# A change to a kernel

A Trainium2 kernel in raw Bass. Each change is traced through the code before it is run; then its result is given, and at the end why.

## The inputs

From the reference program:

~~~python
kernel_name = 'mk_audio_tower_d1_tok_audfeat512_r4_f575de'
~~~

The reference program's inputs, by name, type and shape:

~~~text
x: float32 [64, 256, 128]
L0_tok_W: float32 [128, 640]
L0_tok_b: float32 [128]
L0_tok_gamma: float32 [128]
L0_tok_beta: float32 [128]
L0_attn_pos_emb: float32 [1, 511, 128]
L0_attn_Wq: float32 [128, 128]
L0_attn_bq: float32 [128]
L0_attn_Wk: float32 [128, 128]
L0_attn_bk: float32 [128]
L0_attn_Wv: float32 [128, 128]
L0_attn_bv: float32 [128]
L0_attn_Wp: float32 [128, 128]
L0_attn_bp: float32 [128]
L0_attn_Wo: float32 [128, 128]
L0_attn_bo: float32 [128]
L0_attn_pos_bias_u: float32 [8, 16]
L0_attn_pos_bias_v: float32 [8, 16]
L0_ffn_Wa: float32 [3, 160, 160]
L0_ffn_ba: float32 [3, 160]
L0_ffn_Ws: float32 [3, 160, 160]
L0_ffn_bs: float32 [3, 160]
~~~

## The kernel

This version passes the check below. Parts that the changes do not touch are left out, as marked.

~~~python
import concourse.bass as bass
from concourse import mybir
from concourse.alu_op_type import AluOpType as ALU
from contextlib import ExitStack
F32 = mybir.dt.float32
BF16 = mybir.dt.bfloat16
ACT = mybir.ActivationFunctionType
AX_X = mybir.AxisListType.X
PARTS = 128
QUERY_GROUPS, QUERY_SLOTS = (2, 0, 1, 0), (0, 1, 1, 2, 2, 3)
KEY_GROUPS, KEY_SLOTS = (0, 0, 1, 2), (0, 1, 2, 1, 2, 3)
GROUPS, SLOTS = len(QUERY_GROUPS), len(QUERY_SLOTS)
KEY_PART = tuple(KEY_GROUPS[g] for g in KEY_SLOTS)
# ... lines 14 to 17 left out
def dram(ap, offset, pattern):
    return bass.AP(tensor=ap.tensor, offset=offset, ap=pattern)
class Shapes:
    def __init__(self, x, conv_w, pos_emb, pos_bias_u):
        self.B, self.S, self.D = x.shape
        self.CONTEXT = conv_w.shape[1] // self.D
        self.T = self.S - self.CONTEXT + 1
        self.P = pos_emb.shape[1]
        self.H, self.DK = pos_bias_u.shape
        self.TT = self.T // 2
        self.QT = self.T // 4
        self.J0 = PARTS
# ... lines 30 to 35 stand in the diff
        assert self.D == PARTS and self.H * self.DK == self.D and self.T == 252 and self.B == 64
def build(nc, x, tok_w, tok_b, tok_gamma, tok_beta, pos_emb, wq, bq, wk, bk, wv, bv, wp, bp, wo, bo, bias_u, bias_v,
          out):
    s = Shapes(x, tok_w, pos_emb, bias_u)
    scratch = {
        "q": nc.dram_tensor("scratch_q", [GROUPS * PARTS, s.ROW], BF16, kind="Internal").ap(),
        "k": nc.dram_tensor("scratch_k", [GROUPS * PARTS, s.ROW], BF16, kind="Internal").ap(),
        "p": nc.dram_tensor("scratch_p", [s.H * s.PROWS, s.PW], BF16, kind="Internal").ap(),
        "v": nc.dram_tensor("scratch_v", [s.H * PARTS, s.B * 2 * s.VW], F32, kind="Internal").ap(),
        "h": nc.dram_tensor("scratch_h", [2 * s.TT, s.B * s.D], F32, kind="Internal").ap(),
        "o": nc.dram_tensor("scratch_o", [s.H * 2 * s.B // 16 * PARTS, 4 * s.TT], F32, kind="Internal").ap(),
    }
    with ExitStack() as ctx:
        ident = ctx.enter_context(nc.sbuf_tensor("ident", [PARTS, PARTS], F32))
        ones = ctx.enter_context(nc.sbuf_tensor("ones", [PARTS, PARTS], F32))
        eps = ctx.enter_context(nc.sbuf_tensor("eps", [PARTS, 1], F32))
        zeros = ctx.enter_context(nc.sbuf_tensor("zeros", [PARTS, 1], F32))
# ... lines 53 to 61 stand in the diff
    def sb(name, shape, dt=F32):
        return ctx.enter_context(nc.sbuf_tensor(name, shape, dt))
    def ps(name, shape=(PARTS, 512), dt=F32):
        return ctx.enter_context(nc.psum_tensor(name, list(shape), dt))
# ... lines 66 to 72 stand in the diff
    with ExitStack() as ctx:
        sb, ps, sem = opener(nc, ctx)
        w_in = sb("w_in", [PARTS, s.CONTEXT * s.D])
        w_t = sb("w_t", [PARTS, s.CONTEXT, PARTS])
        vec = sb("vec", [PARTS, 4])
        x_in = sb("x_in", [PARTS, U, 4 * s.D])
# ... lines 79 to 88 stand in the diff
        x_loaded = [sem(f"x_loaded{u}") for u in range(U)]
        w_transposed = sem("w_transposed")
        w_copied = sem("w_copied")
# ... lines 92 to 99 left out
        block = ctx.enter_context(nc.Block())
        @block.sync
        def _(sp):
            sp.dma_start(w_in[:, :], tok_w).then_inc(w_loaded, 16)
            for i, v in enumerate((tok_b, tok_gamma, tok_beta)):
                sp.dma_start(vec[:, i:i + 1], v.rearrange("(p a) -> p a", a=1)).then_inc(vec_loaded, 16)
            def step(k):
                for u in range(U):
                    n = U * k + u
                    wait(sp, x_transposed, n - U + 1)
                    sp.dma_start(x_in[:, u, :].rearrange("p (a c) -> p a c", a=4),
# ... lines 111 to 118 stand in the diff
            nc.gpsimd.memset(ones[:, :], 1.0).then_inc(const_set, 1)
            nc.gpsimd.memset(eps[:, :], EPS).then_inc(const_set, 1)
            nc.gpsimd.memset(zeros[:, :], 0.0).then_inc(const_set, 1)
# ... lines 122 to 127 stand in the diff
            pe.wait_ge(w_loaded, 16)
            for tap in range(s.CONTEXT):
                last = nc.tensor.matmul(w_p[tap // 4][:, PARTS * (tap % 4):PARTS * (tap % 4 + 1)],
                                        w_in[:, PARTS * tap:PARTS * (tap + 1)], ident[:, :], start=True, stop=True,
                                        is_transpose=True)
                if tap == 3 or tap == s.CONTEXT - 1:
                    last.then_inc(w_transposed, 1)
            def transpose_x(u, k):
# ... lines 136 to 138 left out
                for a in range(4):
                    last = nc.tensor.matmul(x_tp[u % 2][:, PARTS * a:PARTS * (a + 1)],
                                            x_in[:, u, PARTS * a:PARTS * (a + 1)], ident[:, :], start=True,
                                            stop=True, is_transpose=True)
                last.then_inc(x_transposed, 1)
            def convolve(u, n):
# ... lines 145 to 147 left out
                for tap in range(s.CONTEXT):
                    last = nc.tensor.matmul(y_p[u % 2][:, 0:NT], w_t[:, tap, :], src[:, :, tap:tap + s.T],
                                            start=(tap == 0), stop=(tap == s.CONTEXT - 1))
                last.then_inc(y_ready, 1)
            def step(k):
                for u in range(U):
                    transpose_x(u, k)
                    if not (isinstance(k, int) and k == 0 and u == 0):
# ... lines 156 to 162 stand in the diff
        def _(act):
            act.wait_ge(w_transposed, 2)
            nc.scalar.activation(w_t[:, 0:4, :].rearrange("p a c -> p (a c)"), w_p[0][:, :], ACT.Copy)\
              .then_inc(w_copied, 1)
            nc.scalar.activation(w_t[:, 4, :], w_p[1][:, 0:PARTS], ACT.Copy).then_inc(w_copied, 1)
            act.wait_ge(vec_loaded, 48)
            def copy_x(u, n):
                act.wait_ge(x_transposed, n + 1)
                wait(act, y_ready, n - 1)
                nc.scalar.activation(x_t[:, u % 2, :], x_tp[u % 2][:, :], ACT.Copy).then_inc(x_copied, 1)
            def copy_y(u, n):
                act.wait_ge(y_ready, n + 1)
                nc.scalar.activation(y[:, bass.ds(NT * n, NT)], y_p[u % 2][:, 0:NT], ACT.Identity,
                                     bias=vec[:, 0:1]).then_inc(y_copied, 1)
            def step(k):
                for u in range(U):
                    copy_x(u, U * k + u)
# ... lines 180 to 186 stand in the diff
            act.wait_ge(const_set, 4)
# ... lines 188 to 193 stand in the diff
                                   y[:, bass.ds(NT * n, NT)]).then_inc(stats_done, 1)
            dve.wait_ge(stats_done, s.PAIRS)
            nc.vector.bn_aggr(mv[:, 0:2], stats[:, :, :].rearrange("p a b -> p (a b)")).then_inc(moments_ready, 1)
# ... lines 197 to 199 left out
            dve.wait_ge(vec_loaded, 48)
            nc.vector.tensor_tensor(norm[:, 0:1], mv[:, 4:5], vec[:, 1:2], ALU.mult).then_inc(norm_step, 1)
            dve.wait_ge(norm_step, 2)
# ... lines 203 to 231 stand in the diff
        xn_t = sb("xn_t", [PARTS, 2, NT])
        stats = sb("stats2", [s.TT, U, 4, 6])
        mv = sb("mv2", [s.TT, U, 4, 2])
        std = sb("std", [s.TT, U, 4])
        rstd = sb("rstd", [s.TT, U, 4])
        q_f = sb("q_f", [PARTS, 2, NT])
        k_f = sb("k_f", [PARTS, 2, NT])
        q_parts = sb("q_parts", [PARTS, 2, 3, 2, GB * s.TT], BF16)
        k_parts = sb("k_parts", [PARTS, 2, 3, GB * s.T], BF16)
        v_sb = sb("v_sb", [PARTS, 2, s.H, GB, 2, s.VW])
        h_p = [ps(f"h_p{i}") for i in range(2)]
# ... lines 243 to 262 stand in the diff
        h_stored = [sem(f"h_stored{u}") for u in range(U)]
        stats_done = sem("stats_done2")
        moments_ready = sem("moments_ready2")
# ... lines 266 to 277 left out
        q_stored = sem("q_stored")
        kv_stored = sem("kv_stored")
        KV_STORES = GROUPS + 1
# ... lines 281 to 308 stand in the diff
                sp.dma_start(dram(scratch["h"], 2 * s.D * n,
                                  [[s.B * s.D, s.TT], [s.TT * s.B * s.D, 2], [1, 2 * s.D]]),
                             h_sb[:, u, :, :].rearrange("p (a b) c -> p a (b c)", a=2)).then_inc(h_stored[u], 16)
            def store_group(count):
                b0, slot = GB * (count - 1), bass.ds((count - 1) % 2, 1)
                sp.wait_ge(q_step, 4 * U * count)
                wait(sp, q_stored, 16 * 2 * GROUPS * count - 16 * 2 * GROUPS)
                for group, part in enumerate(QUERY_GROUPS):
                    for tile in range(2):
                        at = s.ROW * s.DK * group + s.B * s.TT * tile + b0 * s.TT
                        sp.dma_start(dram(scratch["q"], at,
                                          [[s.ROW * s.DK * GROUPS, s.H], [s.ROW, s.DK], [1, GB * s.TT]]),
                                     q_parts[:, slot, part, tile, :].rearrange("p s t -> p (s t)"))\
# ... lines 322 to 324 left out
                for group, part in enumerate(KEY_GROUPS):
                    sp.dma_start(dram(scratch["k"], s.ROW * s.DK * group + b0 * s.T,
                                      [[s.ROW * s.DK * GROUPS, s.H], [s.ROW, s.DK], [1, GB * s.T]]),
                                 k_parts[:, slot, part, :].rearrange("p s t -> p (s t)")).then_inc(kv_stored, 16)
                sp.wait_ge(v_copied, 2 * U * count)
                sp.dma_start(dram(scratch["v"], b0 * 2 * s.VW,
                                  [[s.B * 2 * s.VW, PARTS], [PARTS * s.B * 2 * s.VW, s.H], [1, GB * 2 * s.VW]]),
                             v_sb[:, slot, :, :, :, :].rearrange("p s h b j c -> p (s h) (b j c)"))\
                  .then_inc(kv_stored, 16)
            def step(k):
                for u in range(U):
                    store_h(u, k)
                if not (isinstance(k, int) and k < 2):
                    store_group(k)
            step(0)
            step(1)
            store_group(1)
# ... lines 342 to 366 stand in the diff
                left, zero = k_f[:, u % 2, :], zeros[:, :].to_broadcast([PARTS, NT])
                part = [k_parts[:, bass.ds(k % 2, 1), j, NT * u:NT * (u + 1)].rearrange("p s t -> p (s t)")
                        for j in range(3)]
                nc.gpsimd.tensor_tensor(left, left, part[0], ALU.subtract).then_inc(k_step, 1)
                pool.wait_ge(k_step, 3 * n + 1)
                nc.gpsimd.tensor_tensor(part[1], left, zero, ALU.add).then_inc(k_step, 1)
                pool.wait_ge(k_step, 3 * n + 2)
                nc.gpsimd.tensor_tensor(part[2], left, part[1], ALU.subtract).then_inc(k_step, 1)
            for u in range(U):
                cut_keys(u, 0)
            with pool.Fori(1, STEPS) as k:
                for u in range(U):
# ... lines 379 to 400 stand in the diff
                src = h_t[:, u % 2, :].rearrange("p (b a t) -> p a b t", b=2, a=2)
                for a in range(2):
                    for b in range(2):
                        c = PARTS * (2 * a + b)
                        last = nc.tensor.matmul(h_p[u % 2][0:s.TT, c:c + PARTS], src[:, a, b, :], ident[:, :],
                                                start=True, stop=True, is_transpose=True)
                last.then_inc(h_turned, 1)
            def turn_xn(u, n):
                pe.wait_ge(xn_ready, n + 1)
                wait(pe, xn_copied, n - 1)
                for a in range(2):
                    for b in range(2):
                        c = s.T * b + s.TT * a
                        last = nc.tensor.matmul(xn_p[u % 2][:, c:c + s.TT], xn[:, u % 2, 2 * a + b, :],
                                                ident[0:s.TT, 0:s.TT], start=True, stop=True, is_transpose=True)
                last.then_inc(xn_turned, 1)
            def project(u, n):
# ... lines 418 to 425 stand in the diff
                nc.tensor.matmul(bank[:, :], ones_bf[:, :], bv_stack[:, :], start=True, stop=False, skip_group_check=True)
                for b in range(2):
# ... lines 428 to 434 stand in the diff
                for u in range(U):
                    n = U * k + u
                    turn_h(u, n)
                    if not (isinstance(k, int) and n < 2):
                        turn_xn((u - 2) % U, n - 2)
                    if not (isinstance(k, int) and n < 3):
                        project((u - 3) % U, n - 3)
            step(0)
            with pe.Fori(1, STEPS) as k:
# ... lines 444 to 446 left out
            turn_xn(U - 1, s.PAIRS - 1)
            project(U - 2, s.PAIRS - 2)
# ... lines 449 to 460 stand in the diff
                                     scale=norm[:, 0:1]).then_inc(h_ready, 1)
            def copy_h(u, k):
# ... lines 463 to 466 left out
                nc.scalar.activation(h_sb[:, u, :, :].rearrange("p a c -> p (a c)"), h_p[u % 2][0:s.TT, :], ACT.Copy)\
                  .then_inc(h_copied, 1)
            def deviation(u, n):
                act.wait_ge(moments_ready, n + 1)
                nc.scalar.activation(std[:, u, :], mv[:, u, :, 1], ACT.Sqrt, bias=eps[0:s.TT, 0:1])\
                  .then_inc(std_ready, 1)
            def copy_xn(u, n):
                act.wait_ge(xn_turned, n + 1)
                wait(act, v_projected, n - 1)
                nc.scalar.activation(xn_t[:, u % 2, :], xn_p[u % 2][:, 0:NT], ACT.Copy).then_inc(xn_copied, 1)
            def copy_qkv(u, k):
# ... lines 478 to 496 stand in the diff
                                         .rearrange("p s h b d -> p (s h) b d"), src[0:keys, j, :, :, :], ACT.Copy)\
                      .then_inc(v_copied, 1)
            def step(k, last=False):
                for u in range(U):
                    n = U * k + u
                    if not (last and u == U - 1):
                        make_h((u + 1) % U, n + 1)
                    copy_h(u, k)
                    if not (isinstance(k, int) and n < 1):
                        deviation((u - 1) % U, n - 1)
                    if not (isinstance(k, int) and n < 2):
# ... lines 508 to 515 stand in the diff
            with act.Fori(3, STEPS - 1) as k:
                step(k)
            step(STEPS - 1, last=True)
            deviation(U - 1, s.PAIRS - 1)
            copy_xn(U - 2, s.PAIRS - 2)
            copy_qkv(U - 3, STEPS - 1)
            copy_xn(U - 1, s.PAIRS - 1)
            copy_qkv(U - 2, STEPS - 1)
# ... lines 524 to 554 stand in the diff
                    last = nc.vector.bn_stats(stats[:, u, a, :], h_sb[:, u, a, :])
                last.then_inc(stats_done, 1)
# ... lines 557 to 570 left out
            def cut_queries(u, k):
# ... lines 572 to 575 left out
                left = q_f[:, u % 2, :].rearrange("p (b a t) -> p b a t", b=2, a=2)
                part = [q_parts[:, bass.ds(k % 2, 1), j, :, 2 * s.TT * u:2 * s.TT * (u + 1)]
                        .rearrange("p s a (b t) -> p (s b) a t", b=2) for j in range(3)]
                nc.vector.tensor_copy(part[0], left).then_inc(q_step, 1)
                dve.wait_ge(q_step, 4 * n + 1)
                nc.vector.tensor_tensor(left, left, part[0], ALU.subtract).then_inc(q_step, 1)
                dve.wait_ge(q_step, 4 * n + 2)
                nc.vector.tensor_copy(part[1], left).then_inc(q_step, 1)
                dve.wait_ge(q_step, 4 * n + 3)
                nc.vector.tensor_tensor(part[2], left, part[1], ALU.subtract).then_inc(q_step, 1)
            def step(k):
                for u in range(U):
                    n = U * k + u
                    stats_of(u, n)
                    dve.wait_ge(stats_done, n + 1)
                    if isinstance(k, int) and n < 1:
                        moments(u)
                    else:
                        invert((u - 1) % U, n - 1)
                        moments(u)
                        normalise((u - 1) % U, n - 1)
                    if not (isinstance(k, int) and n < 4):
                        cut_queries(u, k - 1)
# ... lines 599 to 606 left out
def attend_block(nc, s, ident, scratch):
    UNITS = 2 * s.H
    ITERS = 4
# ... lines 610 to 630 left out
    with ExitStack() as ctx:
        sb, ps, sem = opener(nc, ctx)
# ... lines 633 to 652 left out
        pos_loaded = sem("pos_loaded3")
# ... lines 654 to 692 left out
        def _(sp):
# ... lines 694 to 711 left out
            def load_values(g, half):
# ... lines 713 to 715 left out
                sp.dma_start(v_in[:, half, :, :, :].rearrange("p b j c -> p (b j c)"),
                             dram(scratch["v"], head * PARTS * s.B * 2 * s.VW + b0 * 2 * s.VW,
                                  [[s.B * 2 * s.VW, PARTS], [1, HALF * 2 * s.VW]])).then_inc(v_loaded[half], 16)
            def store_o(g):
                sp.wait_ge(o_copied, g + 1)
                row = IB // 4 * s.TT
                sp.dma_start(dram(scratch["o"], g * PARTS * row, [[row, PARTS], [1, row]]),
                             o_sb[:, :, :].rearrange("p m t -> p (m t)")).then_inc(o_stored, 16)
            def load_first_queries(unit):
# ... lines 725 to 733 stand in the diff
                load_queries_keys(0, half)
                load_values(0, half)
# ... lines 736 to 740 left out
            def step(g, first=False, last=False):
                if not last:
                    load_position_scores(g + 1, 0)
                if not first:
                    load_values(g, 1)
                    store_o(g - 1)
                if not last:
                    load_position_scores(g + 1, 1)
                    load_queries_keys(g + 1, 0)
                    load_position_scores(g + 1, 2)
                    load_values(g + 1, 0)
                    load_position_scores(g + 1, 3)
                    load_queries_keys(g + 1, 1)
# ... lines 754 to 760 left out
        def _(pool):
            PART = s.B // ITERS
            def load_positions(i):
                wait(pool, pos_loaded, 16 * (i - WINDOWS))
                wait(pool, bd_ready, CHUNKS * (i - WINDOWS + 1))
                pool.dma_start(pos[:, bass.ds(i % WINDOWS, 1), :].rearrange("p a c -> p (a c)"), window_rows(i))\
                  .then_inc(pos_loaded, 16)
            def load_queries(i):
                wait(pool, q_all_loaded, 16 * (i - ITERS))
                wait(pool, bd_ready, CHUNKS * ITERS * (i // ITERS))
                unit, part = i // ITERS + 1, i % ITERS
# ... lines 772 to 783 left out
        def _(pe):
            pe.wait_ge(ones_placed, 32)
            pe.wait_ge(o_cleared, 1)
            def position_chunk(i, j, c):
                if c == 0:
                    wait(pe, q_all_loaded, 16 * (i - j % ITERS - ITERS))
                    wait(pe, pos_loaded, 16 * (i + 1 - WINDOWS))
# ... lines 791 to 793 left out
                unit, part = j // ITERS, (j // 2) % 2
# ... lines 795 to 801 left out
            def scores(g, p):
# ... lines 803 to 808 left out
                for i in range(2):
                    b, b4 = (2 * p + i) % HALF, (2 * p + i) % QUAD
                    bank, c = s_p[p % 2], s.T * i
# ... lines 812 to 844 left out
            def step(g, j, more, first=False):
                for p in range(NP):
                    scores(g, p)
                    for ahead, c in BESIDE[p]:
                        if ahead <= more:
                            position_chunk(g + ahead, (j + ahead) % CYCLE, c)
                    if not (first and p < 3):
                        back = 3 if p % 2 else 4
                        values(NP * g + p - back, g if p >= back else g - 1, (p - back) % NP, back - 3)
                    if not (first and p < 1):
                        turn_weights(NP * g + p - 1, (p - 1) % NP)
# ... lines 856 to 877 left out
        def _(act):
            def copy_chunk(i, j, c, g):
# ... lines 880 to 883 left out
                nc.scalar.activation(chunk_place(j, c), chunk_made(c), ACT.Copy).then_inc(bd_copied, 1)
            def exps(n, p):
                act.wait_ge(max_ready, n + 1)
                wait(act, e_turned, n - 1)
                for i in range(2):
                    nc.scalar.activation(e_sb[:, p % 2, i, 0:s.T], s_p[p % 2][0:s.TT, s.T * i:s.T * (i + 1)], ACT.Exp,
                                         bias=neg_max[:, p % 4, i:i + 1]).then_inc(exp_done, 1)
            def step(g, j, more):
                for p in range(NP):
                    for ahead, c in BESIDE[p]:
                        if ahead <= more:
                            copy_chunk(g + ahead, (j + ahead) % CYCLE, c, g)
                    exps(NP * g + p, p)
# ... lines 897 to 929 left out
            def step(g, first=False):
                for p in range(NP):
                    maxima(NP * g + p, p)
                    if p == 2 and not first:
                        copy_o(g - 1)
                    if not (first and p < 1):
                        copy_weights(NP * g + p - 1, g if p else g - 1, (p - 1) % NP)
# ... lines 937 to 949 left out
def finish_block(nc, s, wo, bo, ident, ones, eps, zeros, scratch, out):
    U = 4
    QUARTERS = 4
    STEPS = 2 * QUARTERS
    N = STEPS * U
    TILES = 4
    NT = TILES * s.TT
    with ExitStack() as ctx:
        sb, ps, sem = opener(nc, ctx)
# ... lines 959 to 962 left out
        ones_bf = sb("ones_bf4", [3, PARTS], BF16)
# ... lines 964 to 978 left out
        scale = sb("scale4", [s.TT, U, TILES])
        a_p = [ps(f"a_p{i}") for i in range(U)]
        inverse_p = [ps(f"inverse_p{i}") for i in range(U)]
        w_loaded = sem("w_loaded4")
# ... lines 983 to 988 left out
        setup = sem("setup4")
        bias_cut = sem("bias_cut4")
        bias_stacked = sem("bias_stacked4")
# ... lines 992 to 1005 left out
        def place_inverse(engine, half):
            for part in range(3):
                engine.wait_ge(inverse_cut, part + 1)
                engine.dma_start(inverse[s.H * part:s.H * (part + 1), :, 2 * NT * half:2 * NT * (half + 1)],
                                 inverse_parts[64 * half:64 * half + 64, part, :]).then_inc(inverse_placed, 16)
        block = ctx.enter_context(nc.Block())
        @block.sync
        def _(sp):
# ... lines 1014 to 1019 left out
            sp.dma_start(bo_row[0:1, :].rearrange("p (a c) -> p a c", a=TILES),
                         dram(bo, 0, [[s.D, 1], [0, TILES], [1, s.D]])).then_inc(w_loaded, 16)
            sp.dma_start(wo_sb[:, :], wo).then_inc(w_loaded, 16)
            def load(k, u):
                n = U * k + u
                wait(sp, o_normed, n - U + 1)
                sp.dma_start(o_in[:, u, :],
                             dram(scratch["o"], k * iteration + 32 * u * row,
                                  [[STEPS * iteration, s.H], [row, s.DK], [1, row]])).then_inc(o_loaded[u], 16)
                wait(sp, r_ready, n - U + 1)
                sp.dma_start(h_in[:, u, :].rearrange("p (m c) -> p m c", m=TILES),
                             dram(scratch["h"], (k // QUARTERS * s.TT * s.B + k % QUARTERS * 16 + u) * s.D,
                                  [[s.B * s.D, s.TT], [4 * s.D, TILES], [1, s.D]])).then_inc(h_loaded[u], 16)
# ... lines 1033 to 1035 left out
            for part in range(3):
                sp.dma_start(spread[s.H * part:s.H * (part + 1), :], spread_part[:, :]).then_inc(spread_placed, 16)
            sp.wait_ge(bias_cut, 1)
            for part in range(3):
                sp.dma_start(bo_stack[part:part + 1, :], bo_parts[0:1, part, :]).then_inc(bias_stacked, 16)
# ... lines 1041 to 1047 left out
        def _(pool):
            def add(k, u):
# ... lines 1050 to 1060 left out
        def _(pe):
            pe.wait_ge(w_loaded, 32)
            pe.wait_ge(bias_stacked, 48)
            pe.wait_ge(setup, 1)
# ... lines 1065 to 1070 left out
            def project(k, u):
# ... lines 1072 to 1074 left out
                bank = a_p[u]
# ... lines 1076 to 1081 left out
            def step(k, last=False):
                for u in range(U):
                    if not (last and u >= U - 2):
                        spread_inverse(k if u < 2 else k + 1, (u + 2) % U)
                    project(k, u)
# ... lines 1087 to 1093 left out
        def _(act):
# ... lines 1095 to 1098 left out
            def normed(n, u):
                act.wait_ge(coefficients_ready, n + 1)
                wait(act, out_ready, n - 1)
                for b in range(TILES):
                    last = nc.scalar.activation(z_sb[:, u, b, :], r_sb[:, u, b, :], ACT.Identity,
                                                bias=shift[:, u, b:b + 1], scale=scale[:, u, b:b + 1])
# ... lines 1105 to 1111 left out
            def step(k):
                for u in range(U):
                    n = U * k + u
                    deviation(n, u)
                    if not (isinstance(k, int) and u < 2):
                        normed(n - 2, (u - 2) % U)
                    if not (isinstance(k, int) and u < 3):
                        store(k if u >= 3 else k - 1, (u - 3) % U)
# ... lines 1120 to 1128 left out
            for u in range(U):
                act.wait_ge(out_stored[u], 16 * STEPS)
        @block.vector
        def _(dve):
            nc.vector.memset(ones_bf[:, :], 1.0).then_inc(setup, 1)
# ... lines 1134 to 1136 left out
            dve.wait_ge(w_loaded, 32)
            nc.vector.tensor_copy(bo_parts[:, 0, :], bo_row[:, :]).then_inc(setup, 1)
            dve.wait_ge(setup, 2)
            nc.vector.tensor_tensor(bo_row[:, :], bo_row[:, :], bo_parts[:, 0, :], ALU.subtract).then_inc(setup, 1)
            dve.wait_ge(setup, 3)
            nc.vector.tensor_copy(bo_parts[:, 1, :], bo_row[:, :]).then_inc(setup, 1)
            dve.wait_ge(setup, 4)
            nc.vector.tensor_tensor(bo_parts[:, 2, :], bo_row[:, :], bo_parts[:, 1, :], ALU.subtract)\
              .then_inc(bias_cut, 1)
# ... lines 1146 to 1150 left out
            nc.vector.tensor_tensor(sums[:, :], sums[:, :], inverse_parts[:, 0, :], ALU.subtract).then_inc(sums_step, 1)
# ... lines 1152 to 1163 left out
            def residual(k, u):
# ... lines 1165 to 1168 left out
                nc.vector.tensor_tensor(r_sb[:, u, :, :].rearrange("p b c -> p (b c)"), a_p[u][0:s.TT, :],
                                        h_in[:, u, :], ALU.add).then_inc(r_ready, 1)
# ... lines 1171 to 1178 left out
            def invert(n, u):
                dve.wait_ge(std_ready, n + 1)
                nc.vector.reciprocal(scale[:, u, :], std[:, u, :]).then_inc(scale_ready, 1)
            def shift_of(n, u):
                dve.wait_ge(scale_ready, n + 1)
                nc.vector.scalar_tensor_tensor(shift[:, u, :], mv[:, u, :, 0], -1.0, scale[:, u, :], ALU.mult,
                                               ALU.mult).then_inc(coefficients_ready, 1)
            def step(k, last=False):
                for u in range(U):
                    n = U * k + u
                    if not (last and u == U - 1):
                        divide(k if u < U - 1 else k + 1, (u + 1) % U)
                    residual(k, u)
                    dve.wait_ge(stats_done, n + 1)
                    if isinstance(k, int) and n < 1:
                        moments(u)
                    else:
                        invert(n - 1, (u - 1) % U)
                        moments(u)
                        shift_of(n - 1, (u - 1) % U)
# ... lines 1199 to 1225 left out
~~~

## The check

Each version is built for the chip and then run in the instruction-level simulator with its race detector on. The run must end, and the outputs must be finite and agree with the reference within bounds. A version can fail by a data race, a semaphore race, a deadlock, NaN or inf, wrong values, a read of memory that it has not written, or a refusal by the build. The simulator fills memory that was never written with NaN and refuses most reads of bytes that still belong to an earlier tile. The race detector takes semaphore waits and drains, with what follows from them, as order. Queue order serves between TensorE's matmuls and transposes, except in the row-tile case below; on another engine it does not order a compute instruction's write after an earlier compute instruction's read, whatever the distance. It also counts as data races, when nothing orders them, two engines on one PSUM bank and 32-partition quadrant, reads included; two matmuls from different row tiles of one tiling mode into one bank and quadrant; and two Pool instructions in which different Q7 cores both read or both write the same 16 partitions, the cores being counted from each operand's start partition. A wait on an engine's compute instruction covers its earlier compute instructions. Most reads of SBUF or PSUM bytes last written under another tensor's name are refused, padding included.

## Change 1, to the kernel above

~~~diff
--- before.py
+++ after.py
@@ -30,6 +30,7 @@
         self.J1 = self.T - PARTS
         self.PAIRS = self.B // 2
         self.ROW = self.B * self.T
+        self.SCALE = float(self.DK) ** -0.5
         self.VW = self.DK + 1
         self.PW = 512
         self.PROWS = SLOTS * self.DK + 3
@@ -53,9 +54,13 @@
         with ExitStack() as early:
             y = early.enter_context(nc.sbuf_tensor("y", [PARTS, s.ROW], F32))
             norm = early.enter_context(nc.sbuf_tensor("norm", [PARTS, 8], F32))
-            conv_block(nc, s, x, tok_w, tok_b, tok_gamma, tok_beta, ident, ones, eps, zeros, y, norm)
-            project_block(nc, s, pos_emb, wq, bq, wk, bk, wv, bv, wp, bp, bias_u, bias_v, ident, ones, eps, zeros, y, norm,
-                          scratch)
+            w_qkv = early.enter_context(nc.sbuf_tensor("w_qkv", [PARTS, 3, s.D], F32))
+            biases = early.enter_context(nc.sbuf_tensor("biases", [PARTS, 8], F32))
+            bv_stack = early.enter_context(nc.sbuf_tensor("bv_stack", [3, 4 * s.D], BF16))
+            ones_bf = early.enter_context(nc.sbuf_tensor("ones_bf", [3, PARTS], BF16))
+            conv_block(nc, s, x, tok_w, tok_b, tok_gamma, tok_beta, pos_emb, wq, bq, wk, bk, wv, bv, wp, bp, bias_u,
+                       bias_v, w_qkv, biases, bv_stack, ones_bf, ident, ones, eps, zeros, y, norm, scratch)
+            project_block(nc, s, w_qkv, biases, bv_stack, ones_bf, ident, eps, zeros, y, norm, scratch)
         attend_block(nc, s, ident, scratch)
         finish_block(nc, s, wo, bo, ident, ones, eps, zeros, scratch, out)
 def opener(nc, ctx):
@@ -66,7 +71,8 @@
     def sem(name):
         return ctx.enter_context(nc.semaphore(name))
     return sb, ps, sem
-def conv_block(nc, s, x, tok_w, tok_b, tok_gamma, tok_beta, ident, ones, eps, zeros, y, norm):
+def conv_block(nc, s, x, tok_w, tok_b, tok_gamma, tok_beta, pos_emb, wq, bq, wk, bk, wv, bv, wp, bp, bias_u, bias_v,
+               w_qkv, biases, bv_stack, ones_bf, ident, ones, eps, zeros, y, norm, scratch):
     U = 4
     STEPS = s.PAIRS // U
     NT = 2 * s.T
@@ -79,10 +85,38 @@
         x_t = sb("x_t", [PARTS, 2, 2 * s.S])
         stats = sb("stats", [PARTS, s.PAIRS, 6])
         mv = sb("mv", [PARTS, 5])
+        wp_sb = sb("wp_sb", [PARTS, s.D])
+        bv_row = sb("bv_row", [1, 4 * s.D])
+        bv_parts = sb("bv_parts", [1, 3, 4 * s.D], BF16)
+        pos_in = sb("pos_in", [PARTS, 4, s.D])
+        pos_t = sb("pos_t", [PARTS, s.PW])
+        pos_f = sb("pos_f", [PARTS, s.PW])
+        pos_r = sb("pos_r", [PARTS, s.PW])
+        pos_parts = sb("pos_parts", [PARTS, 3, s.PW], BF16)
+        head_mask = sb("head_mask", [PARTS, s.H])
+        vu_block = sb("vu_block", [PARTS, s.H])
+        c_f = sb("c_f", [s.H, s.PW])
+        c_parts = sb("c_parts", [s.H, 3, s.PW], BF16)
         x_tp = [ps(f"x_tp{i}") for i in range(2)]
         y_p = [ps(f"y_p{i}") for i in range(2)]
         w_p = [ps(f"w_p{i}") for i in range(2)]
+        pos_tp = ps("pos_tp")
+        pos_p = ps("pos_p")
         const_set = sem("const_set")
+        weights_loaded = sem("weights_loaded")
+        pos_loaded = sem("pos_loaded")
+        setup = sem("setup")
+        mask_set = sem("mask_set")
+        pos_transposed = sem("pos_transposed")
+        pos_copied = sem("pos_copied")
+        pos_projected = sem("pos_projected")
+        pos_biased = sem("pos_biased")
+        vu_ready = sem("vu_ready")
+        c_ready = sem("c_ready")
+        pos_cut = sem("pos_cut")
+        bias_cut = sem("bias_cut")
+        bias_stacked = sem("bias_stacked")
+        tables_stored = sem("tables_stored")
         ident_ready = sem("ident_ready")
         w_loaded = sem("w_loaded")
         vec_loaded = sem("vec_loaded")
@@ -111,8 +145,33 @@
                                  dram(x, 2 * s.S * s.D * n, [[s.D, PARTS], [PARTS * s.D, 4], [1, s.D]]))\
                       .then_inc(x_loaded[u], 16)
             step(0)
-            with sp.Fori(1, STEPS) as k:
+            for dst, w in ((w_qkv[:, 0, :], wq), (w_qkv[:, 1, :], wk), (w_qkv[:, 2, :], wv), (wp_sb[:, :], wp)):
+                sp.dma_start(dst, w).then_inc(weights_loaded, 16)
+            for i, v in enumerate((bq, bk, bp)):
+                sp.dma_start(biases[:, i:i + 1], v.rearrange("(p a) -> p a", a=1)).then_inc(weights_loaded, 16)
+            for i, v in enumerate((bias_u, bias_v)):
+                sp.dma_start(biases[:, 3 + i:4 + i], dram(v, 0, [[1, PARTS], [1, 1]])).then_inc(weights_loaded, 16)
+            sp.dma_start(bv_row[0:1, :].rearrange("p (a c) -> p a c", a=4), dram(bv, 0, [[s.D, 1], [0, 4], [1, s.D]]))\
+              .then_inc(weights_loaded, 16)
+            for a in range(4):
+                rows = min(PARTS, s.P - PARTS * a)
+                sp.dma_start(pos_in[0:rows, a, :], pos_emb[0, PARTS * a:PARTS * a + rows, :]).then_inc(pos_loaded, 16)
+            step(1)
+            sp.wait_ge(bias_cut, 1)
+            for part in range(3):
+                sp.dma_start(bv_stack[part:part + 1, :], bv_parts[0:1, part, :]).then_inc(bias_stacked, 16)
+            sp.wait_ge(pos_cut, 2)
+            for slot in range(SLOTS):
+                sp.dma_start(dram(scratch["p"], s.PW * s.DK * slot,
+                                  [[s.PW * s.PROWS, s.H], [s.PW, s.DK], [1, s.PW]]),
+                             pos_parts[:, KEY_PART[slot], :]).then_inc(tables_stored, 16)
+            for part in range(3):
+                sp.dma_start(dram(scratch["p"], s.PW * (SLOTS * s.DK + part), [[s.PW * s.PROWS, s.H], [1, s.PW]]),
+                             c_parts[:, part, :]).then_inc(tables_stored, 16)
+            with sp.Fori(2, STEPS) as k:
                 step(k)
+            sp.wait_ge(bias_stacked, 48)
+            sp.wait_ge(tables_stored, 16 * (SLOTS + 3))
         @block.gpsimd
         def _(pool):
             nc.gpsimd.memset(ident[:, :], 0.0).then_inc(const_set, 1)
@@ -122,6 +181,15 @@
             pool.wait_ge(const_set, 4)
             nc.gpsimd.affine_select(out=ident[:, :], in_=ident[:, :], compare_op=ALU.not_equal, fill=1.0, base=0,
                                     pattern=[[-1, PARTS]], channel_multiplier=1).then_inc(ident_ready, 1)
+            pool.wait_ge(ident_ready, 1)
+            nc.gpsimd.memset(head_mask[:, :], 1.0).then_inc(mask_set, 1)
+            pool.wait_ge(mask_set, 1)
+            nc.gpsimd.affine_select(out=head_mask[:, :], in_=head_mask[:, :], compare_op=ALU.is_ge, fill=0.0, base=0,
+                                    pattern=[[-s.DK, s.H]], channel_multiplier=1).then_inc(mask_set, 1)
+            pool.wait_ge(mask_set, 2)
+            nc.gpsimd.affine_select(out=head_mask[:, :], in_=head_mask[:, :], compare_op=ALU.is_ge, fill=0.0,
+                                    base=s.DK - 1, pattern=[[s.DK, s.H]], channel_multiplier=-1)\
+              .then_inc(mask_set, 1)
         @block.tensor
         def _(pe):
             pe.wait_ge(ident_ready, 1)
@@ -156,7 +224,23 @@
                         convolve((u - 1) % U, U * k + u - 1)
             pe.wait_ge(w_copied, 2)
             step(0)
-            with pe.Fori(1, STEPS) as k:
+            pe.wait_ge(pos_loaded, 64)
+            for a in range(4):
+                rows = min(PARTS, s.P - PARTS * a)
+                last = nc.tensor.matmul(pos_tp[:, PARTS * a:PARTS * a + rows], pos_in[0:rows, a, :],
+                                        ident[0:rows, 0:rows], start=True, stop=True, is_transpose=True)
+            last.then_inc(pos_transposed, 1)
+            step(1)
+            pe.wait_ge(weights_loaded, 160)
+            pe.wait_ge(pos_copied, 1)
+            nc.tensor.matmul(pos_p[:, 0:s.P], wp_sb[:, :], pos_t[:, 0:s.P], start=True, stop=True)\
+              .then_inc(pos_projected, 1)
+            step(2)
+            pe.wait_ge(pos_biased, 1)
+            pe.wait_ge(vu_ready, 1)
+            nc.tensor.matmul(pos_tp[0:s.H, 0:s.P], vu_block[:, :], pos_f[:, 0:s.P], start=True, stop=True)\
+              .then_inc(c_ready, 1)
+            with pe.Fori(3, STEPS) as k:
                 step(k)
             convolve(U - 1, s.PAIRS - 1)
         @block.scalar
@@ -180,7 +264,14 @@
                     if not (isinstance(k, int) and k == 0 and u == 0):
                         copy_y((u - 1) % U, U * k + u - 1)
             step(0)
-            with act.Fori(1, STEPS) as k:
+            act.wait_ge(pos_transposed, 1)
+            nc.scalar.activation(pos_t[:, 0:s.P], pos_tp[:, 0:s.P], ACT.Copy).then_inc(pos_copied, 1)
+            step(1)
+            act.wait_ge(pos_projected, 1)
+            act.wait_ge(setup, 3)
+            nc.scalar.activation(pos_f[:, 0:s.P], pos_p[:, 0:s.P], ACT.Identity, bias=biases[:, 2:3])\
+              .then_inc(pos_biased, 1)
+            with act.Fori(2, STEPS) as k:
                 step(k)
             copy_y(U - 1, s.PAIRS - 1)
             act.wait_ge(moments_ready, 1)
@@ -188,6 +279,31 @@
             nc.scalar.activation(mv[:, 2:3], mv[:, 1:2], ACT.Sqrt, bias=eps[:, 0:1]).then_inc(std_ready, 1)
         @block.vector
         def _(dve):
+            dve.wait_ge(weights_loaded, 160)
+            nc.vector.tensor_scalar(biases[:, 5:6], biases[:, 0:1], biases[:, 3:4], s.SCALE, ALU.add, ALU.mult).then_inc(setup, 1)
+            nc.vector.tensor_scalar(biases[:, 6:7], biases[:, 4:5], biases[:, 3:4], s.SCALE, ALU.subtract, ALU.mult)\
+              .then_inc(setup, 1)
+            nc.vector.memset(pos_f[:, s.P:s.PW], 0.0).then_inc(setup, 1)
+            dve.wait_ge(setup, 3)
+            dve.wait_ge(mask_set, 3)
+            nc.vector.tensor_scalar(vu_block[:, :], head_mask[:, :], biases[:, 6:7], None, ALU.mult).then_inc(vu_ready, 1)
+            nc.vector.memset(c_f[:, s.P:s.PW], 0.0).then_inc(setup, 1)
+            dve.wait_ge(c_ready, 1)
+            nc.vector.tensor_copy(c_f[:, 0:s.P], pos_tp[0:s.H, 0:s.P]).then_inc(setup, 1)
+            dve.wait_ge(setup, 5)
+            nc.vector.memset(ones_bf[:, :], 1.0).then_inc(setup, 1)
+            dve.wait_ge(setup, 6)
+            done = 6
+            for full, left, part, cut in ((bv_row, bv_row, bv_parts, bias_cut), (c_f, c_f, c_parts, pos_cut),
+                                          (pos_f, pos_r, pos_parts, pos_cut)):
+                nc.vector.tensor_copy(part[:, 0, :], full[:, :]).then_inc(setup, 1)
+                dve.wait_ge(setup, done + 1)
+                nc.vector.tensor_tensor(left[:, :], full[:, :], part[:, 0, :], ALU.subtract).then_inc(setup, 1)
+                dve.wait_ge(setup, done + 2)
+                nc.vector.tensor_copy(part[:, 1, :], left[:, :]).then_inc(setup, 1)
+                dve.wait_ge(setup, done + 3)
+                nc.vector.tensor_tensor(part[:, 2, :], left[:, :], part[:, 1, :], ALU.subtract).then_inc(cut, 1)
+                done += 3
             with dve.Fori(0, s.PAIRS) as n:
                 dve.wait_ge(y_copied, n + 1)
                 nc.vector.bn_stats(stats[:, bass.ds(n, 1), :].rearrange("p a b -> p (a b)"),
@@ -203,29 +319,13 @@
             nc.vector.tensor_tensor(mv[:, 3:4], mv[:, 0:1], norm[:, 0:1], ALU.mult).then_inc(norm_step, 1)
             dve.wait_ge(norm_step, 3)
             nc.vector.tensor_tensor(norm[:, 1:2], vec[:, 2:3], mv[:, 3:4], ALU.subtract)
-def project_block(nc, s, pos_emb, wq, bq, wk, bk, wv, bv, wp, bp, bias_u, bias_v, ident, ones, eps, zeros, y, norm, scratch):
+def project_block(nc, s, w_qkv, biases, bv_stack, ones_bf, ident, eps, zeros, y, norm, scratch):
     U = 4
     STEPS = s.PAIRS // U
     NT = 2 * s.T
     GB = 2 * U
-    SCALE = float(s.DK) ** -0.5
     with ExitStack() as ctx:
         sb, ps, sem = opener(nc, ctx)
-        w_qkvp = sb("w_qkvp", [PARTS, 4, s.D])
-        vec = sb("vec2", [PARTS, 8])
-        bv_row = sb("bv_row", [1, 4 * s.D])
-        bv_parts = sb("bv_parts", [1, 3, 4 * s.D], BF16)
-        bv_stack = sb("bv_stack", [3, 4 * s.D], BF16)
-        ones_bf = sb("ones_bf", [3, PARTS], BF16)
-        pos_in = sb("pos_in", [PARTS, 4, s.D])
-        pos_t = sb("pos_t", [PARTS, s.PW])
-        pos_f = sb("pos_f", [PARTS, s.PW])
-        pos_r = sb("pos_r", [PARTS, s.PW])
-        pos_parts = sb("pos_parts", [PARTS, 3, s.PW], BF16)
-        head_mask = sb("head_mask", [PARTS, s.H])
-        vu_block = sb("vu_block", [PARTS, s.H])
-        c_f = sb("c_f", [s.H, s.PW])
-        c_parts = sb("c_parts", [s.H, 3, s.PW], BF16)
         h_t = sb("h_t", [PARTS, 2, NT])
         h_sb = sb("h_sb", [s.TT, U, 4, s.D])
         xn = sb("xn", [s.TT, 2, 4, s.D])
@@ -243,20 +343,7 @@
         xn_p = [ps(f"xn_p{i}") for i in range(2)]
         q_p, k_p = ps("q_p"), ps("k_p")
         v_p = [ps(f"v_p{i}") for i in range(2)]
-        w_loaded = sem("w_loaded2")
-        pos_loaded = sem("pos_loaded")
-        setup = sem("setup")
         pool_set = sem("pool_set")
-        pos_transposed = sem("pos_transposed")
-        pos_copied = sem("pos_copied")
-        pos_projected = sem("pos_projected")
-        pos_biased = sem("pos_biased")
-        vu_ready = sem("vu_ready")
-        c_ready = sem("c_ready")
-        pos_cut = sem("pos_cut")
-        bias_cut = sem("bias_cut")
-        bias_stacked = sem("bias_stacked")
-        tables_stored = sem("tables_stored")
         h_ready = sem("h_ready")
         h_turned = sem("h_turned")
         h_copied = sem("h_copied")
@@ -281,28 +368,6 @@
         block = ctx.enter_context(nc.Block())
         @block.sync
         def _(sp):
-            for i, w in enumerate((wq, wk, wv, wp)):
-                sp.dma_start(w_qkvp[:, i, :], w).then_inc(w_loaded, 16)
-            for i, v in enumerate((bq, bk, bp)):
-                sp.dma_start(vec[:, i:i + 1], v.rearrange("(p a) -> p a", a=1)).then_inc(w_loaded, 16)
-            for i, v in enumerate((bias_u, bias_v)):
-                sp.dma_start(vec[:, 3 + i:4 + i], dram(v, 0, [[1, PARTS], [1, 1]])).then_inc(w_loaded, 16)
-            sp.dma_start(bv_row[0:1, :].rearrange("p (a c) -> p a c", a=4), dram(bv, 0, [[s.D, 1], [0, 4], [1, s.D]]))\
-              .then_inc(w_loaded, 16)
-            for a in range(4):
-                rows = min(PARTS, s.P - PARTS * a)
-                sp.dma_start(pos_in[0:rows, a, :], pos_emb[0, PARTS * a:PARTS * a + rows, :]).then_inc(pos_loaded, 16)
-            sp.wait_ge(bias_cut, 1)
-            for part in range(3):
-                sp.dma_start(bv_stack[part:part + 1, :], bv_parts[0:1, part, :]).then_inc(bias_stacked, 16)
-            sp.wait_ge(pos_cut, 2)
-            for slot in range(SLOTS):
-                sp.dma_start(dram(scratch["p"], s.PW * s.DK * slot,
-                                  [[s.PW * s.PROWS, s.H], [s.PW, s.DK], [1, s.PW]]),
-                             pos_parts[:, KEY_PART[slot], :]).then_inc(tables_stored, 16)
-            for part in range(3):
-                sp.dma_start(dram(scratch["p"], s.PW * (SLOTS * s.DK + part), [[s.PW * s.PROWS, s.H], [1, s.PW]]),
-                             c_parts[:, part, :]).then_inc(tables_stored, 16)
             def store_h(u, k):
                 n = U * k + u
                 sp.wait_ge(h_copied, n + 1)
@@ -342,25 +407,16 @@
             with sp.Fori(2, STEPS) as k:
                 step(k)
             store_group(STEPS)
-            sp.wait_ge(tables_stored, 16 * (SLOTS + 3))
             for u in range(U):
                 sp.wait_ge(h_stored[u], 16 * STEPS)
             sp.wait_ge(q_stored, 16 * 2 * GROUPS * STEPS)
             sp.wait_ge(kv_stored, 16 * KV_STORES * STEPS)
         @block.gpsimd
         def _(pool):
-            nc.gpsimd.memset(head_mask[:, :], 1.0).then_inc(pool_set, 1)
+            nc.gpsimd.memset(v_sb[:, :, :, :, :, :], 0.0).then_inc(pool_set, 1)
             pool.wait_ge(pool_set, 1)
-            nc.gpsimd.affine_select(out=head_mask[:, :], in_=head_mask[:, :], compare_op=ALU.is_ge, fill=0.0, base=0,
-                                    pattern=[[-s.DK, s.H]], channel_multiplier=1).then_inc(pool_set, 1)
+            nc.gpsimd.memset(v_sb[:, :, :, :, :, s.DK:s.VW], 1.0).then_inc(pool_set, 1)
             pool.wait_ge(pool_set, 2)
-            nc.gpsimd.affine_select(out=head_mask[:, :], in_=head_mask[:, :], compare_op=ALU.is_ge, fill=0.0,
-                                    base=s.DK - 1, pattern=[[s.DK, s.H]], channel_multiplier=-1)\
-              .then_inc(pool_set, 1)
-            nc.gpsimd.memset(v_sb[:, :, :, :, :, :], 0.0).then_inc(pool_set, 1)
-            pool.wait_ge(pool_set, 4)
-            nc.gpsimd.memset(v_sb[:, :, :, :, :, s.DK:s.VW], 1.0).then_inc(pool_set, 1)
-            pool.wait_ge(pool_set, 5)
             def cut_keys(u, k):
                 n = U * k + u
                 pool.wait_ge(k_biased, n + 1)
@@ -379,22 +435,6 @@
                     cut_keys(u, k)
         @block.tensor
         def _(pe):
-            pe.wait_ge(pos_loaded, 64)
-            for a in range(4):
-                rows = min(PARTS, s.P - PARTS * a)
-                last = nc.tensor.matmul(h_p[0][:, PARTS * a:PARTS * a + rows], pos_in[0:rows, a, :],
-                                        ident[0:rows, 0:rows], start=True, stop=True, is_transpose=True)
-            last.then_inc(pos_transposed, 1)
-            pe.wait_ge(w_loaded, 160)
-            pe.wait_ge(pos_copied, 1)
-            nc.tensor.matmul(q_p[:, 0:s.P], w_qkvp[:, 3, :], pos_t[:, 0:s.P], start=True, stop=True)\
-              .then_inc(pos_projected, 1)
-            pe.wait_ge(pos_biased, 1)
-            pe.wait_ge(vu_ready, 1)
-            nc.tensor.matmul(k_p[0:s.H, 0:s.P], vu_block[:, :], pos_f[:, 0:s.P], start=True, stop=True)\
-              .then_inc(c_ready, 1)
-            pe.wait_ge(pos_cut, 2)
-            pe.wait_ge(bias_stacked, 48)
             def turn_h(u, n):
                 pe.wait_ge(h_ready, n + 1)
                 wait(pe, h_copied, n - 1)
@@ -418,8 +458,8 @@
                 pe.wait_ge(xn_copied, n + 1)
                 wait(pe, q_biased, n)
                 wait(pe, k_biased, n)
-                nc.tensor.matmul(q_p[:, 0:NT], w_qkvp[:, 0, :], xn_t[:, u % 2, :], start=True, stop=True)
-                nc.tensor.matmul(k_p[:, 0:NT], w_qkvp[:, 1, :], xn_t[:, u % 2, :], start=True, stop=True)\
+                nc.tensor.matmul(q_p[:, 0:NT], w_qkv[:, 0, :], xn_t[:, u % 2, :], start=True, stop=True)
+                nc.tensor.matmul(k_p[:, 0:NT], w_qkv[:, 1, :], xn_t[:, u % 2, :], start=True, stop=True)\
                   .then_inc(qk_projected, 1)
                 wait(pe, v_copied, 2 * (n - 1))
                 bank = v_p[u % 2]
@@ -428,7 +468,7 @@
                     for j, keys in enumerate((s.J0, s.J1)):
                         c = PARTS * (2 * b + j)
                         lhs = xn_t[:, u % 2, s.T * b + PARTS * j:s.T * b + PARTS * j + keys]
-                        last = nc.tensor.matmul(bank[0:keys, c:c + PARTS], lhs, w_qkvp[:, 2, :], start=False,
+                        last = nc.tensor.matmul(bank[0:keys, c:c + PARTS], lhs, w_qkv[:, 2, :], start=False,
                                                 stop=True, skip_group_check=True)
                 last.then_inc(v_projected, 1)
             def step(k):
@@ -449,12 +489,6 @@
             project(U - 1, s.PAIRS - 1)
         @block.scalar
         def _(act):
-            act.wait_ge(pos_transposed, 1)
-            nc.scalar.activation(pos_t[:, 0:s.P], h_p[0][:, 0:s.P], ACT.Copy).then_inc(pos_copied, 1)
-            act.wait_ge(pos_projected, 1)
-            act.wait_ge(setup, 3)
-            nc.scalar.activation(pos_f[:, 0:s.P], q_p[:, 0:s.P], ACT.Identity, bias=vec[:, 2:3])\
-              .then_inc(pos_biased, 1)
             def make_h(u, n):
                 wait(act, h_turned, n - 1)
                 nc.scalar.activation(h_t[:, u % 2, :], y[:, bass.ds(NT * n, NT)], ACT.Relu, bias=norm[:, 1:2],
@@ -478,19 +512,19 @@
                 n = U * k + u
                 act.wait_ge(qk_projected, n + 1)
                 wait(act, q_step, 4 * (n - 1))
-                nc.scalar.activation(q_f[:, u % 2, :], q_p[:, 0:NT], ACT.Identity, bias=vec[:, 5:6], scale=SCALE)\
+                nc.scalar.activation(q_f[:, u % 2, :], q_p[:, 0:NT], ACT.Identity, bias=biases[:, 5:6], scale=s.SCALE)\
                   .then_inc(q_biased, 1)
                 wait(act, k_step, 3 * (n - 1))
                 slot = bass.ds(k % 2, 1)
                 if u == 0:
                     wait(act, kv_stored, 16 * KV_STORES * (k - 1))
                 nc.scalar.activation(k_parts[:, slot, 0, NT * u:NT * (u + 1)].rearrange("p s t -> p (s t)"),
-                                     k_p[:, 0:NT], ACT.Identity, bias=vec[:, 1:2])
-                nc.scalar.activation(k_f[:, u % 2, :], k_p[:, 0:NT], ACT.Identity, bias=vec[:, 1:2])\
+                                     k_p[:, 0:NT], ACT.Identity, bias=biases[:, 1:2])
+                nc.scalar.activation(k_f[:, u % 2, :], k_p[:, 0:NT], ACT.Identity, bias=biases[:, 1:2])\
                   .then_inc(k_biased, 1)
                 act.wait_ge(v_projected, n + 1)
                 if isinstance(k, int) and k == 0 and u == 0:
-                    act.wait_ge(pool_set, 5)
+                    act.wait_ge(pool_set, 2)
                 src = v_p[u % 2][:, :].rearrange("p (b j h d) -> p j h b d", b=2, j=2, h=s.H)
                 for j, keys in enumerate((s.J0, s.J1)):
                     nc.scalar.activation(v_sb[0:keys, slot, :, 2 * u:2 * u + 2, j, 0:s.DK]
@@ -508,8 +542,6 @@
                         copy_xn((u - 2) % U, n - 2)
                     if not (isinstance(k, int) and n < 3):
                         copy_qkv((u - 3) % U, k if u >= 3 else k - 1)
-            act.wait_ge(setup, 3)
-            act.wait_ge(pos_cut, 2)
             make_h(0, 0)
             for k in range(3):
                 step(k)
@@ -524,31 +556,6 @@
             copy_qkv(U - 1, STEPS - 1)
         @block.vector
         def _(dve):
-            dve.wait_ge(w_loaded, 160)
-            nc.vector.tensor_scalar(vec[:, 5:6], vec[:, 0:1], vec[:, 3:4], SCALE, ALU.add, ALU.mult).then_inc(setup, 1)
-            nc.vector.tensor_scalar(vec[:, 6:7], vec[:, 4:5], vec[:, 3:4], SCALE, ALU.subtract, ALU.mult)\
-              .then_inc(setup, 1)
-            nc.vector.memset(pos_f[:, s.P:s.PW], 0.0).then_inc(setup, 1)
-            dve.wait_ge(setup, 3)
-            dve.wait_ge(pool_set, 3)
-            nc.vector.tensor_scalar(vu_block[:, :], head_mask[:, :], vec[:, 6:7], None, ALU.mult).then_inc(vu_ready, 1)
-            nc.vector.memset(c_f[:, s.P:s.PW], 0.0).then_inc(setup, 1)
-            dve.wait_ge(c_ready, 1)
-            nc.vector.tensor_copy(c_f[:, 0:s.P], k_p[0:s.H, 0:s.P]).then_inc(setup, 1)
-            dve.wait_ge(setup, 5)
-            nc.vector.memset(ones_bf[:, :], 1.0).then_inc(setup, 1)
-            dve.wait_ge(setup, 6)
-            done = 6
-            for full, left, part, cut in ((bv_row, bv_row, bv_parts, bias_cut), (c_f, c_f, c_parts, pos_cut),
-                                          (pos_f, pos_r, pos_parts, pos_cut)):
-                nc.vector.tensor_copy(part[:, 0, :], full[:, :]).then_inc(setup, 1)
-                dve.wait_ge(setup, done + 1)
-                nc.vector.tensor_tensor(left[:, :], full[:, :], part[:, 0, :], ALU.subtract).then_inc(setup, 1)
-                dve.wait_ge(setup, done + 2)
-                nc.vector.tensor_copy(part[:, 1, :], left[:, :]).then_inc(setup, 1)
-                dve.wait_ge(setup, done + 3)
-                nc.vector.tensor_tensor(part[:, 2, :], left[:, :], part[:, 1, :], ALU.subtract).then_inc(cut, 1)
-                done += 3
             def stats_of(u, n):
                 dve.wait_ge(h_copied, n + 1)
                 for a in range(4):
@@ -725,9 +732,9 @@
                 sp.dma_start(q_all[0:STACK, unit, :, :].rearrange("p b t -> p (b t)"),
                              query_rows(0, unit * s.B * s.TT, s.B * s.TT))\
                   .then_inc(first_queries_loaded[unit], 16)
+            load_first_queries(0)
             for i in range(WINDOWS):
                 sp.dma_start(pos[:, i, :], window_rows(i)).then_inc(first_pos_loaded, 16)
-            load_first_queries(0)
             sp.wait_ge(ones_placed, 32)
             load_first_queries(1)
             for half in range(2):
~~~

### Trace

1. The hunks, in order.
- `Shapes`: adds `self.SCALE`.
- Top level: adds `w_qkv`, `biases`, `bv_stack` and `ones_bf` in `early`. Both call signatures change.
- `conv_block` tensors: `wp_sb`, `bv_row`, `bv_parts`, `pos_in`, `pos_t`, `pos_f`, `pos_r`, `pos_parts`, `head_mask`, `vu_block`, `c_f`, `c_parts`. Banks `pos_tp` and `pos_p`. Fourteen semaphores.
- Conv sync queue: loads after `step(0)`, then `step(1)`, then waits on `bias_cut` and `pos_cut` with stores, then `Fori(2, STEPS)` and the tail waits.
- Conv Pool: builds `head_mask` under `mask_set`.
- Conv TensorE: position transposes after `step(0)`, projection after `step(1)`, head product after `step(2)`, then `Fori(3, STEPS)`.
- Conv ScalarE: two activations, then `Fori(2, STEPS)`.
- Conv VectorE: the whole setup chain, ahead of the `bn_stats` loop.
- `project_block`: the same work is removed, names become `w_qkv`/`biases`, and `pool_set` counts to 2.
- `attend_block`: `load_first_queries(0)` moves before the window loads.

2. Signatures and space. The `conv_block` call passes `pos_emb ... bias_v, w_qkv, biases, bv_stack, ones_bf, ident, ones, eps, zeros, y, norm, scratch`, in the order of its `def`. The `project_block` call also matches. PSUM in the conv block is `x_tp` 2, `y_p` 2, `w_p` 2, `pos_tp` 1 and `pos_p` 1, which makes 8 banks of 8. In SBUF `y` takes 16128 * 4 = 64512 bytes per partition. The new tensors add roughly 25 KiB beside `x_in` (8 KiB), far under the 208 KiB usable. This closes.

3. Counts. `weights_loaded` gets 4 weights + 3 vectors + 2 head biases + 1 `bv_row` = 10 DMAs, 160 in all, and the waits ask for 160. `pos_loaded` gets 4 * 16 = 64. `mask_set` reaches 3 and VectorE waits for 3. All of these agree.

4. TensorE and ScalarE over the first trips. With U = 4, TensorE `step(0)` transposes pairs 0 to 3 and convolves 0 to 2. ScalarE `step(0)` copies x for 0 to 3 and y for 0 to 2, so it reaches `act.wait_ge(pos_transposed, 1)` without needing anything later from TensorE. TensorE then waits `pos_loaded` 64, which comes from DMAs issued right after the sync queue's `step(0)`. The transposes increment `pos_transposed`, and ScalarE writes `pos_t`. Next comes `step(1)`, pairs 4 to 7, on both engines. TensorE has `weights_loaded` 160 and `pos_copied` 1, and writes `pos_p`. ScalarE waits `pos_projected` 1 and `setup` 3. VectorE gives `setup` 3 before it waits on anything but `weights_loaded`. So `pos_f` is written, and no cycle exists up to this point.

5. Can the reuse of `pos_tp` by the head product race with its earlier reader? ScalarE reads it before `pos_copied`, and TensorE passed `pe.wait_ge(pos_copied, 1)` before that matmul. VectorE reads it after `c_ready`. The bank is ordered. `vu_block` is ordered by `vu_ready`. VectorE's memset covers `pos_f` columns from `s.P` up, disjoint from ScalarE's 0:P.

6. VectorE chain. After `vu_ready` it executes `dve.wait_ge(c_ready, 1)`, then copies `c_f`, waits `setup` 5, sets `ones_bf`, and waits `setup` 6. Only then does the cut loop start. Its first trip, for `bv_row`, gives `bias_cut` 1. The second and third trips give `pos_cut` 2. So even `bias_cut`, whose data needs no position product, stands behind `c_ready`.

7. Who gives `c_ready`? TensorE does, by the `vu_block` matmul that follows `step(2)`. That `step(2)` calls `transpose_x(u, 2)` for pairs n = 8, 9, 10, 11, which read `x_in[:, u, ...]`. Those rows come from the sync queue's `step(2)`, the third load into each slot.

8. Where does the sync queue issue pair 8? Its order is `step(0)` (pairs 0 to 3), the weight and position loads, `step(1)` (pairs 4 to 7), `sp.wait_ge(bias_cut, 1)`, the `bv_stack` DMAs, `sp.wait_ge(pos_cut, 2)`, the stores, and then `with sp.Fori(2, STEPS)`. With `STEPS` = 32 / 4 = 8, pair 8 is loaded on the first trip of that loop, behind both waits. Within `step(1)` the waits on `x_transposed` are for 1 to 4, met by TensorE's `step(0)`, so the queue does reach the `bias_cut` wait.

9. The ring:
- The sync queue holds at `bias_cut` >= 1.
- `bias_cut` needs VectorE past `c_ready` >= 1.
- `c_ready` needs TensorE to finish `step(2)`.
- TensorE's `transpose_x(0, 2)` needs pair 8 in `x_in[:, 0, :]`, which the sync queue has not issued.

The first lines of `transpose_x`, where its wait on `x_loaded[u]` would stand, are left out. The printed parts show `x_loaded` as one semaphore per slot, incremented by 16 per load. The loads of `x_in` have no other possible consumer than `transpose_x`, so a third load on slot 0 must be waited for there, at 48, while the semaphore stands at 32.

10. Does any queue break the ring? ScalarE in its `Fori` at k = 2 waits `x_transposed` 9, which TensorE has not given. Pool is finished after `mask_set` 3. No other queue loads `x_in` in the printed lines, and no other instruction increments `bias_cut`. A queue executes its waits in order, so the x loads cannot pass the `bias_cut` wait. The ring holds on every schedule.

11. Was the same chain safe before? In `project_block` it ran before any pipeline step, with TensorE's three products back to back and no x loads behind the sync wait. The new placement of `step(2)` ahead of `c_ready` is what ties the two together. A product after `step(1)` would depend only on pairs up to 7.

12. The remaining places, briefly. In `project_block`, `bv_stack`, `ones_bf`, `biases` and `w_qkv` are written in the conv block, and the sync queue waits `bias_stacked` 48 and `tables_stored` 16 * (SLOTS + 3) at its end. `v_sb` needs `pool_set` 2, which matches its two memsets. In the attend block the moved `load_first_queries(0)` increments its own semaphore, so its order against the window loads matters to no printed wait.

13. Weighing. Operands, counts, banks and space close where the printed lines allow. The ring in step 9 is certain, is met in the first kernel phase, and comes before any output exists. No data race was found ahead of it. The forecast is a deadlock, with the sync queue at `bias_cut`, VectorE at `c_ready` and TensorE at the x load of pair 8.

Verdict before the run: it deadlocks (chance of passing: 3 in 100).

### Result

The version deadlocked.

~~~text
DeadlockException: Deadlock detected!
simulate(): machine quiescent with 17 timeline(s) still parked — deadlock:
  core 0 I-271: parked on SemWait { wait: SyncWait { sync_type: semaphore, id: 118, ant_name: Some("x_loaded0"), wait_mode: sem_ge_imm, wait_value: Some(48), wait_reg: None }, receive_overhead_ns: 12 }
  core 0 I-465: parked on SemWait { wait: SyncWait { sync_type: semaphore, id: 124, ant_name: Some("x_transposed"), wait_mode: sem_ge_reg, wait_value: None, wait_reg: Some("Activation_tmp_461") }, receive_overhead_ns: 4 }
  core 0 I-533: parked on SemWait { wait: SyncWait { sync_type: semaphore, id: 110, ant_name: Some("c_ready"), wait_mode: sem_ge_imm, wait_value: Some(1), wait_reg: None }, receive_overhead_ns: 7 }
[cut]
~~~

## Trying a fix

Step 9 found this ring: I-271 waits for 48 on `x_loaded0` (pair 8), I-533 for `c_ready` 1, and the message is cut. Pairs 8 to 11 must load before `sp.wait_ge(bias_cut, 1)`; issuing them there keeps TensorE's overlap with `step(2)`.

~~~diff
--- before.py
+++ after.py
@@ -158,4 +158,5 @@
                 sp.dma_start(pos_in[0:rows, a, :], pos_emb[0, PARTS * a:PARTS * a + rows, :]).then_inc(pos_loaded, 16)
             step(1)
+            step(2)
             sp.wait_ge(bias_cut, 1)
             for part in range(3):
@@ -169,5 +170,5 @@
                 sp.dma_start(dram(scratch["p"], s.PW * (SLOTS * s.DK + part), [[s.PW * s.PROWS, s.H], [1, s.PW]]),
                              c_parts[:, part, :]).then_inc(tables_stored, 16)
-            with sp.Fori(2, STEPS) as k:
+            with sp.Fori(3, STEPS) as k:
                 step(k)
             sp.wait_ge(bias_stacked, 48)
~~~

The added loads wait for `x_transposed` 5 to 8, all given by TensorE's `step(1)`. TensorE can then finish `step(2)` and give `c_ready`, and the sync queue reaches pair 12 after the cuts. `Fori(3, STEPS)` keeps eight loads per slot. No tensor or semaphore is added. The remaining risk is a second fault in the later blocks, such as a left-out line that still needs a removed name or wait; none shows in the printed lines. Chance of passing: 88 in 100.

The patched version passed the check.

The run confirms that the ring is gone; the patched version was not run on a chip. It cures the fault with no new semaphore; the `bv_stack` and table stores now stand behind the waits of four more x loads. It gives up no part of the change; pairs from 12 on still load behind the cuts. The cause's "must load before" holds only while the head product follows `step(2)`. Issuing that product before TensorE's `step(2)` is another place; it was not run. The two hunks were tested only together.

## Why change 1 failed

The deciding rule comes from the code: each queue meets its waits in program order, so a load behind a wait cannot help to release it. Before the change the chain ran in `project_block`, where the sync queue had no x loads and TensorE made its products before any pipeline step. A chip would hang too (not run); the Trainium skill's page on debugging hangs lists unsatisfiable semaphore waits as a cause.

The trace in hindsight. The forecast was right. Steps 6 to 9 decided it, and they hold. Step 9 inferred the wait at 48 because the first lines of `transpose_x` are left out; the printed wait value settles that inference. The sync queue's wait on `bias_cut` is not in the printed part of the message; it follows from the printed code, and the patch that loads pairs 8 to 11 ahead of it passed. Step 10's ScalarE wait on `x_transposed` is confirmed by name, while its value 9 is held in a register and stays unprinted. The passing run of the patched version agrees with step 12, which found nothing wrong in the later blocks.

To carry over. When setup work is threaded between steps of a running pipeline, list for each new wait on the loading queue which engine releases it, and check that this engine's release does not stand, directly or through another engine, behind a step whose loads the same queue issues only after that wait.
